# Gated cross-attention block followed by a top-2 mixture of experts

A Trainium2 kernel in raw Bass, and a series of changes to it. Each change is traced through the code, then its result is given.

The kernel takes 4096 rows of width 256 as 32 tiles of 128 and gives each engine its own program. `over_tiles` unrolls the first and last steps of each program and puts the middle rounds in a hardware loop. An attention pass leaves the residual rows in `X`. A shared-expert pass (`"sh"`) then normalises tiles into the eight slots of `x2` and `x2_row`, while the router runs between its steps and the Pool engine scatters rows by expert. An expert pass (`"ex"`) covers 72 row tiles, and a last pass (`"late"`) finishes the remaining shared-expert tiles while the vector engine combines the outputs. Only counted semaphores order the engines and DMAs, so most waits stand for a fixed number of increments per tile.

## The inputs

The reference program's inputs, by name, type and shape:

~~~text
x: float32 [64, 64, 256]
ctx_1024: float32 [64, 64, 128]
g_xattn: float32 [1]
g_ffn: float32 [1]
L0_xattn_Wq: float32 [256, 256]
L0_xattn_bq: float32 [256]
L0_xattn_Wk: float32 [128, 256]
L0_xattn_bk: float32 [256]
L0_xattn_Wv: float32 [128, 256]
L0_xattn_bv: float32 [256]
L0_xattn_Wkv_dca: float32 [128, 512]
L0_xattn_bkv_dca: float32 [512]
L0_xattn_qn_w: float32 [16]
L0_xattn_qn_b: float32 [16]
L0_xattn_kn_w: float32 [16]
L0_xattn_kn_b: float32 [16]
L0_xattn_kn_dca_w: float32 [16]
L0_xattn_kn_dca_b: float32 [16]
L0_xattn_Wo: float32 [256, 256]
L0_xattn_bo: float32 [256]
L0_ffn_gate_weight: float32 [8, 256]
L0_ffn_w_gate: float32 [8, 176, 256]
L0_ffn_w_up: float32 [8, 176, 256]
L0_ffn_w_down: float32 [8, 256, 176]
L0_ffn_sw_gate: float32 [352, 256]
L0_ffn_sw_up: float32 [352, 256]
L0_ffn_sw_down: float32 [256, 352]
~~~

## The kernel

This version passes the check below. Parts that the changes do not touch are left out, as marked.

~~~python
from contextlib import ExitStack
import concourse.bass as bass
from concourse import mybir
ALU = mybir.AluOpType
ACT = mybir.ActivationFunctionType
AX = mybir.AxisListType
F32 = mybir.dt.float32
F32R = mybir.dt.float32r
I32 = mybir.dt.int32
P = 128
def gated_cross_attention_and_moe(nc, a, out):
    T, D = a["x"].shape
    W = D + 2
    NS = 64
    NQ = T // NS
    NM, ND = 48, 16
    NK = NM + ND
    HD = 16
    H = D // HD
    NT = T // P
    DC = D // P
    G = P // 32
    LATE = 8
    NX = 8
    AHEAD_X = 6
    EARLY = 4
    NG = 8
    SCALE = float(HD) ** -0.5
    RSQRT_SEED = 0x5F3759DF
    E = a["gateT"].shape[1]
    EBITS = (E - 1).bit_length()
    F = 176
    FS = 2 * F
    NE = (2 * T + E * (P - 1)) // P
    NE += -NE % 8
    CUTS = {"sh": [(k, min(k + P, FS)) for k in range(0, FS, P)], "ex": [(k, min(k + P, F)) for k in range(0, F, P)]}
    CUTS["late"] = CUTS["sh"]
    with ExitStack() as ctx:
        def sb(name, shape, dt=F32):
            return ctx.enter_context(nc.sbuf_tensor(name, shape, dt))
        def pb(name, shape, dt=F32):
            return ctx.enter_context(nc.psum_tensor(name, shape, dt))
        def sem(name):
            return ctx.enter_context(nc.semaphore(name))
        ident = sb("ident", [P, P])
        proj = [sb(f"proj_{n}", [P, 8, D], F32R) for n in "hl"]
        WQ, WKM, WVM, WKD, WVD, WO = 0, 2, 3, 4, 5, 6
        rows_r = sb("rows_r", [64, 4 * D], F32R)
        masks_r = sb("masks_r", [64, P], F32R)
        vecs = sb("vecs", [P, 6])
        gates = sb("gates", [P, 2])
        tg = sb("tg", [P, 2])
        par_mask = sb("par_mask", [P, 2])
        kvec = sb("kvec", [P, 2, 4])
        csum = sb("csum", [P, 5, H])
        bsum = sb("bsum", [4, 2 * H])
        gateT = sb("gateT", [P, DC, E])
        e_idx = sb("e_idx", [P, E])
        tok_idx = sb("tok_idx", [P, NT])
        WALL = a["w_all"].shape[1]
        PIECE = 384
        NPIECE = WALL // PIECE
        w_all = [sb(f"w_all_{n}", [P, WALL], F32R) for n in "hl"]
        at = 0
        views = []
        for chunks, width in ((DC, E * 2 * F), (2, E * D), (DC, 2 * FS), (3, D)):
            views.append([w[:, at:at + chunks * width].rearrange("p (c n) -> p c n", c=chunks) for w in w_all])
            at += chunks * width
        gu, dn, sgu, sdn = views
        assert at == WALL and WALL % PIECE == 0 and NPIECE <= NT
        yTs = [sb(f"yT_{n}", [P, 2, 2, 2, NK], F32R) for n in "hl"]
        xTs = [sb(f"xT_{n}", [P, 2, DC, P], F32R) for n in "hl"]
        hTs = [sb(f"hT_{n}", [P, 2, 3, P], F32R) for n in "hl"]
        idx = sb("idx", [P, NX, 2], mybir.dt.uint32)
        dest = sb("dest", [P, 4, 1], mybir.dt.uint32)
        c15 = sb("c15", [P, 2 * H + 1])
        pad_row = sb("pad_row", [P, W])
        X = sb("X", [P, NT, D])
# ... lines 79 to 85 left out
        ARENA = 10 * 1024 + 992
        arena = sb("arena", [P, ARENA])
        used = [0]
        def take(*shape, dt=F32):
            n = 1
            for d in shape:
                n *= d
            at, used[0] = used[0], used[0] + n
            assert used[0] <= ARENA
            ap = arena[:, at:at + n]
            if dt != F32:
                ap = ap.bitcast(dt)
            names = "abcde"[:len(shape)]
            return ap.rearrange("p (" + " ".join(names) + ") -> p " + " ".join(names),
                                **dict(zip(names, shape))) if len(shape) > 1 else ap
        y_in = take(2, P)
        stage = take(2, PIECE)
        xn = take(2, D)
        sq = take(2 * D)
        NV = 2 * H + 1
# ... lines 106 to 110 left out
        qk = take(2, 2 * D)
        qT = take(2, DC, P)
        kT = take(2, DC * 2, 2, NK).rearrange("p b (c h) s k -> p b c h s k", c=DC)
        vbd = take(4, 2, H // 2, 2 * HD).rearrange("p b s j (h d) -> p b s j h d", h=2)
        S = take(2, G, 4, NK)
# ... lines 116 to 118 left out
        PT = take(G, DC, P)
# ... lines 120 to 226 left out
        def ge(eng, s, value):
            if not isinstance(value, int) or value > 0:
                eng.wait_ge(s, value)
        def settle(eng):
            eng.sem_inc(s_passed[eng], 1)
        def over_tiles(eng, step, n=NT, unroll=2, low=0, ahead=2, behind=1):
            first = max(unroll, -(-behind // unroll) * unroll)
            rounds = max(0, (n - ahead - first) // unroll)
            for i in range(low, min(first, n + max(behind, 2))):
                step(i, i % unroll)
            if rounds:
                with eng.Fori(first // unroll, first // unroll + rounds) as r:
                    for b in range(unroll):
                        step(r * unroll + b, b)
            for i in range(first + rounds * unroll, n + max(behind, 2)):
                step(i, i % unroll)
        def over_attention(eng, step):
            over_tiles(eng, step, NT, 4, -3, 4, behind=5)
        def passes(t, b, each, ring=4):
            return (t // ring) * each if isinstance(t, int) else (t - b) * (each // ring)
        def at_tile(ap, t, width=1):
            return ap[:, t * width:(t + 1) * width] if isinstance(t, int) else ap[:, bass.ds(t * width, width)]
        def real(t, n=NT):
            return not isinstance(t, int) or 0 <= t < n
        def heads(ap):
            return ap.rearrange("p (h d) -> p h d", d=HD)
        xs = nc.dram_tensor("rows_by_expert", [NE * P, W], F32, kind="Internal").ap()
        ys = nc.dram_tensor("outputs_by_token", [2 * T + 4 * P, D], F32, kind="Internal").ap()
        def row_tile(dram, t):
            return dram[t * P:(t + 1) * P] if isinstance(t, int) else dram[bass.ts(t, P)]
        bank = [pS[:, 0, :], pS[:, 1, :], pS[:, 2, :], pS[:, 3, :], pQK[:], pV[:],
                pT[:].rearrange("p a c n -> p (a c n)"), pCO[:]]
        def gate_up(k, b):
            if k != "ex":
                return bank[2 * b][:, 0:FS], bank[2 * b + 1][:, 0:FS]
            return bank[2 * b][:, 0:F], bank[2 * b][:, F:2 * F]
        p_xT, p_hT, p_y = bank[4], bank[5], bank[6]
        def with_more(step, after):
            def more(i, b):
                step(i, b)
                for f in after.get(i, ()) if isinstance(i, int) else ():
                    f()
            return more
        def ffn_pe(pe, k, n, after={}):
            U = 8
# ... lines 272 to 277 left out
            def load_expert(t, tb):
                if tb == 0:
                    r = t // 8
                    pe.reg_load(eight, te[0:1, r:r + 1] if isinstance(t, int) else te[0:1, bass.ds(r, 1)])
                pe.reg_alu(regs[tb % 4], eight, EBITS * tb, ALU.logical_shift_right)
                pe.reg_alu(regs[tb % 4], regs[tb % 4], (1 << EBITS) - 1, ALU.bitwise_and)
            def products(dst, pairs):
                last = len(pairs) - 1
                for m, ((xh, xl), (wh, wl)) in enumerate(pairs):
                    pe.matmul(dst, xh, wl, start=(m == 0), stop=False)
                    pe.matmul(dst, xl, wh, start=False, stop=False)
                    r = pe.matmul(dst, xh, wh, start=False, stop=(m == last))
                return r
            def step(i, b):
                b2, o = b % 2, 1 - b % 2
                def transpose_x(t, tb):
                    if k != "ex":
                        pe.wait_ge(s["x"], t + 1)
                        src = x2[:, tb, :] if k == "sh" else x2_late[:, tb % 4, :]
                    else:
                        r = tb % 4
                        pe.wait_ge(s_xs[r], passes(t, r, 16) + 16)
                        src = rows_in[:, r, :]
                    ge(pe, s["xl"], t)
                    for c in range(DC):
                        m = pe.transpose(p_xT[:, c * P:(c + 1) * P], src[:, c * P:(c + 1) * P], ident[:])
                    m.then_inc(s["xt"], 1)
                if isinstance(i, int) and i == 0:
                    transpose_x(0, 0)
                    if k == "ex":
# ... lines 308 to 316 left out
                if real(i, n):
                    pe.wait_ge(s["xl"], i + 1)
                    ge(pe, s["h"], i - 1)
                    x = [(xTs[0][:, b2, c, :], xTs[1][:, b2, c, :]) for c in range(DC)]
                    if k != "ex":
                        for m, dst in enumerate(gate_up(k, b2)):
                            r = products(dst, [(x[c], [w[:, c, m * FS:(m + 1) * FS] for w in sgu]) for c in range(DC)])
                    else:
                        e = pe.snap(regs[b % 4], min_val=0, max_val=E - 1)
                        cols = bass.ds(e * (2 * F), 2 * F)
                        r = products(bank[2 * b2][:, 0:2 * F], [(x[c], [w[:, c, cols] for w in gu]) for c in range(DC)])
                    r.then_inc(s["gu"], 1)
                if k == "ex" and real(i + 1, n):
                    load_expert(i + 1, (b + 1) % 8)
                if real(i - 2, n):
                    t = i - 2
                    pe.wait_ge(s["hl"], t + 1)
                    ge(pe, s["yd"], t)
                    h = [(hTs[0][0:k1 - k0, b2, m, :], hTs[1][0:k1 - k0, b2, m, :]) for m, (k0, k1) in enumerate(cuts)]
                    if k != "ex":
                        w = [[w[0:k1 - k0, m, :] for w in sdn] for m, (k0, k1) in enumerate(cuts)]
                    else:
                        e = pe.snap(regs[(b - 2) % 4], min_val=0, max_val=E - 1)
                        w = [[w[0:k1 - k0, m, bass.ds(e * D, D)] for w in dn] for m, (k0, k1) in enumerate(cuts)]
                    products(p_y[:, 0:D], list(zip(h, w))).then_inc(s["y"], 1)
            over_tiles(pe, with_more(step, after), n, U)
        def ffn_act(act, k, n):
            s, cuts = ffn[k], CUTS[k]
            def high_x(t, b):
                act.wait_ge(s["xt"], t + 1)
                ge(act, s["gu"], t - 1)
                act.activation(xTs[0][:, b].rearrange("p c n -> p (c n)"), p_xT[:, 0:D], ACT.Copy).then_inc(s["xh"], 1)
            def step(i, b):
                e, o = b % 2, 1 - b % 2
                if isinstance(i, int) and i == 0:
                    high_x(0, 0)
                if real(i + 1, n):
                    high_x(i + 1, o)
                if real(i - 1, n):
                    act.wait_ge(s["ht"], i)
                    ge(act, s["y"], i - 2)
                    for m, (k0, k1) in enumerate(cuts):
                        r = act.activation(hTs[0][0:k1 - k0, o, m, :], p_hT[0:k1 - k0, m * P:(m + 1) * P], ACT.Copy)
                    r.then_inc(s["hh"], 1)
                if real(i, n):
                    act.wait_ge(s["gu"], i + 1)
                    ge(act, s["h"], i - 1)
                    act.activation(sg[:, e, 0:cuts[-1][1]], gate_up(k, e)[0], ACT.Silu).then_inc(s["silu"], 1)
                if k == "ex" and real(i - 2, n):
                    act.wait_ge(s["y"], i - 1)
                    r = (b - 2) % 4
                    ge(act, s_ys[r], passes(i - 2, r, 16))
                    act.activation(y_sb[:, r, :], p_y[:, 0:D], ACT.Copy).then_inc(s["yd"], 1)
            over_tiles(act, step, n, 4)
        def ffn_dve(dve, k, n, make_x, after={}, makes=None):
            U = NX if k == "sh" else 4
            A = AHEAD_X if k == "sh" else 3
            s, cuts = ffn[k], CUTS[k]
            def goal(i):
                return min(i + A, max(i + 3, 2 * i - 1)) if i >= 0 else 2
            def rest_x(t, b):
                dve.wait_ge(s["xh"], t + 1)
                ge(dve, s["gu"], t - 1)
                dve.tensor_tensor(xTs[1][:, b].rearrange("p c n -> p (c n)"), p_xT[:, 0:D],
                                  xTs[0][:, b].rearrange("p c n -> p (c n)").bitcast(F32), ALU.subtract).then_inc(s["xl"], 1)
            def step(i, b):
                e, o = b % 2, 1 - b % 2
                if isinstance(i, int) and i == 0:
                    if make_x:
                        for t in range(3):
                            make_x(t, t)
                    rest_x(0, 0)
                if real(i + 1, n):
                    rest_x(i + 1, o)
                if real(i - 1, n):
                    dve.wait_ge(s["hh"], i)
                    ge(dve, s["y"], i - 2)
                    for m, (k0, k1) in enumerate(cuts):
                        r = dve.tensor_tensor(hTs[1][0:k1 - k0, o, m, :], p_hT[0:k1 - k0, m * P:(m + 1) * P],
                                              hTs[0][0:k1 - k0, o, m, :].bitcast(F32), ALU.subtract)
                    r.then_inc(s["hl"], 1)
                if real(i, n):
                    dve.wait_ge(s["silu"], i + 1)
                    ge(dve, s["ht"], i - 1)
                    w = cuts[-1][1]
                    dve.tensor_tensor(hid[:, e, 0:w], sg[:, e, 0:w], gate_up(k, e)[1], ALU.mult).then_inc(s["h"], 1)
                if make_x:
                    for t in range(goal(i - 1) + 1, goal(i) + 1) if isinstance(i, int) else (i + A,):
                        if real(t, makes or n):
                            make_x(t, (b + A) % U if not isinstance(t, int) else t % U)
                if k == "ex" and real(i, n):
                    dve.wait_ge(s_xs[b], passes(i, b, 16) + 16)
                    dve.tensor_scalar(rank_off[:, b:b + 1], rows_in[:, b, D + 1:W], at_tile(te_f, i), 1.0,
                                      ALU.not_equal, ALU.mult).then_inc(s_second, 1)
                    dve.tensor_scalar(pad_off[:, b:b + 1], rows_in[:, b, D + 1:W], -1.0, float(P * b),
                                      ALU.is_equal, ALU.mult).then_inc(s_second, 1)
                    dve.wait_ge(s_second, 2 * i + 2)
                    ge(dve, s_ys[b], passes(i, b, 16))
                    dve.scalar_tensor_tensor(out=dest[:, b, :], in0=rank_off[:, b:b + 1], scalar=rows_in[:, b, D:D + 1],
                                             in1=pad_off[:, b:b + 1], op0=ALU.add, op1=ALU.add).then_inc(s_dest, 1)
                if k != "ex" and real(i - 2, n):
                    t = i - 2 if k == "sh" else i - 2 + NT - LATE
                    dve.wait_ge(s["y"], i - 1)
                    dve.scalar_tensor_tensor(out=X[:, t, :], in0=p_y[:, 0:D], scalar=tg[:, 1:2], in1=X[:, t, :],
                                             op0=ALU.mult, op1=ALU.add).then_inc(s["yd"], 1)
            over_tiles(dve, with_more(step, after), n, U, ahead=A)
        def router(dve):
            count = [0]
            p_counts = bank[7].rearrange("p (n t e) -> p n t e", n=2, e=E)
            sums = {}
            def done(ins):
                count[0] += 1
                ins.then_inc(s_rs_, 1)
                dve.wait_ge(s_rs_, count[0])
            def over_e(v):
                return v.unsqueeze(2).broadcast_to([P, NT, E])
            def over_t(v):
                return v.unsqueeze(1).broadcast_to([P, NT, E])
            def exponents():
                dve.wait_ge(s_lg, NT)
                dve.tensor_copy(token_e1[:, :, 0], tok_idx[:])
                p_lg = p_logits.rearrange("p (t e) -> p t e", e=E)
                done(dve.tensor_reduce(r1, p_lg, AX.X, ALU.max))
                dve.tensor_tensor(lg, p_lg, over_e(r1), ALU.subtract).then_inc(s_rx, 1)
            def choose():
                dve.wait_ge(s_re, 1)
                done(dve.tensor_reduce(r1, lg, AX.X, ALU.add))
                done(dve.reciprocal(r1, r1))
                done(dve.tensor_tensor(lg, lg, over_e(r1), ALU.mult))
                e1 = token_e1[:, :, 1]
                for w, oh, e in ((w1, oh1, e1), (w2, oh2, r2)):
                    done(dve.tensor_reduce(w, lg, AX.X, ALU.max))
                    done(dve.tensor_tensor(cand, lg, over_e(w), ALU.is_lt))
                    done(dve.scalar_tensor_tensor(out=cand, in0=cand, scalar=float(E), in1=over_t(e_idx[:]), op0=ALU.mult, op1=ALU.add))
                    done(dve.tensor_reduce(e, cand, AX.X, ALU.min))
                    done(dve.tensor_tensor(oh, over_t(e_idx[:]), over_e(e), ALU.is_equal))
# ... lines 453 to 456 left out
            def weights():
                done(dve.tensor_tensor(wsum, w1, w2, ALU.add))
                done(dve.tensor_scalar(wsum, wsum, 1e-20, None, ALU.add))
                done(dve.reciprocal(wsum, wsum))
                done(dve.tensor_tensor(w1, w1, wsum, ALU.mult))
                done(dve.tensor_tensor(w2, w2, wsum, ALU.mult))
            def prefix():
                dve.wait_ge(s_cnt, 1)
                done(dve.tensor_copy(cumA, p_counts[:, 1]))
                src, dst, d = cumA, cumB, 1
                while d < NT:
                    done(dve.tensor_copy(dst[:, 0:d, :], src[:, 0:d, :]))
                    done(dve.tensor_tensor(dst[:, d:NT, :], src[:, d:NT, :], src[:, 0:NT - d, :], ALU.add))
                    src, dst, d = dst, src, 2 * d
                done(dve.tensor_tensor(pfx, src, p_counts[:, 0], ALU.add))
                done(dve.tensor_tensor(pfx, pfx, p_counts[:, 1], ALU.subtract))
                sums["tiles"] = src
# ... lines 474 to 489 left out
            def positions():
                for oh, pf in ((oh1, pos1f), (oh2, pos2f)):
                    done(dve.tensor_tensor(cand, oh, pfx, ALU.mult))
                    done(dve.tensor_reduce(pf, cand, AX.X, ALU.add))
                dve.tensor_copy(pos[:, :, 0], pos1f)
                dve.tensor_copy(pos[:, :, 1], pos2f).then_inc(s_pos, 1)
            def tile_experts():
                dve.wait_ge(s_tri, 4 * 16)
                a_ = sums["ends"]
                done(dve.tensor_tensor(ge_end, j_idx.unsqueeze(2).broadcast_to([P, NE, E]),
                                       a_.unsqueeze(1).broadcast_to([P, NE, E]), ALU.is_ge))
                done(dve.tensor_reduce(te_f, ge_end, AX.X, ALU.add))
                done(dve.tensor_scalar(te_f, te_f, float(E - 1), None, ALU.min))
                done(dve.tensor_tensor(ge_end[:, :, 0], te_f, place_value, ALU.mult))
                done(dve.tensor_reduce(te8, ge_end[:, :, 0].rearrange("p (r m) -> p r m", m=8), AX.X, ALU.add))
                dve.tensor_copy(te, te8).then_inc(s_te, 1)
            return exponents, choose, prefix, starts, positions, weights, tile_experts
        N_W, N_K = 9 * 16, 4 * 16
        Q = NT // 4
        @block.sync
        def _(sp):
            def load_y(t, b):
                if real(t):
                    ge(sp, s_y, t - 1)
                    src = a["ctxT"][:, bass.ts(t, P)] if not isinstance(t, int) else a["ctxT"][:, t * P:(t + 1) * P]
                    sp.dma_start(y_in[:, b, :], src).then_inc(s_yl[b], 16)
# ... lines 516 to 553 left out
            def load_rows(j, b):
                if real(j, NE):
                    ge(sp, ffn["ex"]["xt"], j - 3)
                    ge(sp, s_dest, j - 3)
                    sp.dma_start(rows_in[:, b, :], row_tile(xs, j)).then_inc(s_xs[b], 16)
            def expert_io(i, b):
                load_rows(i + 3, (b + 3) % 4)
# ... lines 561 to 565 left out
            def load_outputs(t, b):
                if real(t):
                    ge(sp, s_os[b], passes(t, b, 16, NG))
                    both_ranks = ys[0:2 * T, :].rearrange("(t r) d -> t (r d)", r=2)
                    sp.dma_start(g[:, b].rearrange("p r d -> p (r d)"), row_tile(both_ranks, t)).then_inc(s_g[b], 16)
            def store_out(t, b):
                if real(t):
                    sp.wait_ge(s_cmb, t + 1)
                    sp.dma_start(row_tile(out, t), g[:, b, 1, :]).then_inc(s_os[b], 16)
            AHEAD = NG - 2
            def combine_io(i, b):
                load_outputs(i + AHEAD, (b + AHEAD) % NG)
                store_out(i, b)
# ... lines 579 to 586 left out
        def _(pool):
# ... lines 588 to 631 left out
            def normalise(t, b):
                pool.wait_ge(s_rd, t + 1)
                for n, (k0, k1) in enumerate(((0, NM), (NM, NK))):
                    p = S[:, b, :, :, k0:k1].rearrange("p g c k -> p (g c) k")
                    r = den[:, b, n, :].unsqueeze(2).broadcast_to([P, H, k1 - k0])
                    pool.tensor_tensor(p, p, r, ALU.mult).then_inc(s_nm, 1)
            def step(i, b):
                even, odd = b % 2, (b + 1) % 2
                if real(i + 3):
                    spread_y(i + 3, odd)
                if real(i + 2, NT + 5):
                    newton(i + 2, even)
                if real(i):
                    normalise(i, even)
                if real(i, NPIECE):
                    pool.wait_ge(s_high, i + 1)
                    settle(pool)
                    pool.tensor_tensor(at_tile(w_all[1], i, PIECE), stage[:, even, :],
                                       at_tile(w_all[0], i, PIECE).bitcast(F32), ALU.subtract).then_inc(s_split, 1)
            over_attention(pool, step)
            pool.wait_ge(s_zf, 16)
            pool.wait_ge(s_pos, 1)
            def places(i, b):
                pool.tensor_copy(idx[:, b, :], pos[:, i, :]).then_inc(s_idx, 1)
                return [bass.IndirectOffsetOnAxis(ap=idx[:, b, n:n + 1], axis=0) for n in range(2)]
            def scatter(i, b):
                if real(i):
                    ge(pool, s_sc1[b], passes(i, b, 32, NX))
                    settle(pool)
                    to = places(i, b)
                    pool.wait_ge(s_idx, i + 1)
                    pool.wait_ge(ffn["sh"]["x"], i + 1)
                    settle(pool)
                    for n in range(2):
                        pool.indirect_dma_start(xs, to[n], x2_row[:, b, :], None).then_inc(s_sc1[b], 16)
            over_tiles(pool, scatter, unroll=NX)
            def scatter_back(i, b):
                if real(i, NE):
                    pool.wait_ge(s_dest, i + 1)
                    pool.wait_ge(ffn["ex"]["yd"], i + 1)
                    settle(pool)
                    to = bass.IndirectOffsetOnAxis(ap=dest[:, b, 0:1], axis=0)
                    pool.indirect_dma_start(ys, to, y_sb[:, b, :], None).then_inc(s_ys[b], 16)
            over_tiles(pool, scatter_back, NE, 4)
        @block.scalar
        def _(act):
            act.wait_ge(s_w, N_W)
            act.activation(masks_r[:], row_masks, ACT.Copy)
            act.wait_ge(s_cen, 1)
            act.wait_ge(s_zero, 2)
            act.activation(rows_r[0:4, :], rows, ACT.Copy).then_inc(s_rh, 1)
            for n in range(2):
                act.activation(proj[0][:, 4 * n:4 * n + 4], w_in[:, 4 * n:4 * n + 4], ACT.Copy).then_inc(s_wh, 1)
            act.wait_ge(s_st, 1)
            act.activation(rstd1[:, 0:Q], rstd1[:, 0:Q], ACT.Sqrt).then_inc(s_rt, 1)
            def step(i, b):
                even, odd = b % 2, (b + 1) % 2
                if real(i + 2):
                    t = i + 2
# ... lines 691 to 693 left out
                    ge(act, s_tq, t - 1)
                    act.activation(qk[:, even, :], pQK[:], ACT.Copy).then_inc(s_raw, 1)
                if real(i):
                    act.wait_ge(s_mx, 2 * (i + 1))
                    act.activation(S[:, even], S[:, even], ACT.Exp, scale=SCALE).then_inc(s_ex, 1)
                if real(i - 1):
                    t = i - 1
                    act.wait_ge(s_pt, t + 1)
                    ge(act, s_pv, t)
                    act.activation(PT.rearrange("p g c n -> p g (c n)"), p_pt, ACT.Copy).then_inc(s_pe, 1)
                if real(i + 1):
                    t = i + 1
                    act.wait_ge(s_tq, t + 1)
                    ge(act, s_sc, t - 1)
                    act.activation(qT[:, odd].rearrange("p c n -> p (c n)"), pT[:, 0].rearrange("p c n -> p (c n)"),
                                   ACT.Identity, scale=vecs[:, 0:1], bias=vecs[:, 1:2])
                    for par in range(2):
                        for n, (k0, k1) in enumerate(((0, NM), (NM, NK))):
                            m = act.activation(
                                kT[:, odd, :, par, :, k0:k1],
                                pT[:, 1].rearrange("p c (s k) -> p c s k", s=2)[:, :, :, k0:k1],
                                ACT.Identity, scale=kvec[:, par, 2 * n:2 * n + 1], bias=kvec[:, par, 2 * n + 1:2 * n + 2])
                    m.then_inc(s_qe, 1)
                if real(i - 1):
                    t = i - 1
                    act.wait_ge(s_pv, t + 1)
                    ge(act, s_wo, t - 1)
                    act.activation(hTs[0][:, odd, 0:DC], p_c, ACT.Copy).then_inc(s_ch, 1)
                if real(i, NPIECE):
                    n = (i - even) * 8 + 16 if not isinstance(i, int) else (i // 2 + 1) * 16
                    act.wait_ge(s_ws[even], n)
                    settle(act)
                    act.activation(at_tile(w_all[0], i, PIECE), stage[:, even, :], ACT.Copy).then_inc(s_high, 1)
                if real(i + 3) or real(i - 4):
                    if real(i - 4):
                        act.wait_ge(s_t2, i - 3)
                        if real(i + 3):
                            act.wait_ge(s_tx, i + 4)
                        ge(act, s_lg, i - 4)
                        act.activation(x2aT.rearrange("p c n -> p (c n)"), pT[:, 1].rearrange("p c n -> p (c n)"),
                                       ACT.Copy).then_inc(s_e2, 1)
                if real(i + 3):
                    t = i + 3
                    act.wait_ge(s_tx, t + 1)
                    ge(act, s_pqk, t - 1)
                    act.activation(xTs[0][:, odd].rearrange("p c n -> p (c n)"), p_x, ACT.Copy).then_inc(s_xh, 1)
                if real(i + 2):
                    t = i + 2
                    act.wait_ge(s_proj, t + 1)
                    ge(act, s_pv, t - 3)
                    pairs = p_v.rearrange("p (j h d) -> p j h d", h=2, d=HD)
                    for s in range(2):
                        for par in range(2):
                            m = act.activation(vbd[64 * par:64 * par + 64, (b + 2) % 4, s, :, par, :],
                                               pairs[64 * s:64 * s + 64, :, par, :], ACT.Copy)
                    m.then_inc(s_vev, 1)
            def attention(i, b):
                step(i, b)
                if isinstance(i, int) and i == -1:
                    act.wait_ge(s_st, 2)
                    act.activation(rstd1[:, Q:NT], rstd1[:, Q:NT], ACT.Sqrt).then_inc(s_rt, 1)
                    act.activation(tg[:], gates[:], ACT.Tanh).then_inc(s_tg, 1)
            over_attention(act, attention)
            act.wait_ge(s_rx, 1)
            act.activation(lg, lg, ACT.Exp).then_inc(s_re, 1)
            ffn_act(act, "sh", NT - LATE)
            ffn_act(act, "ex", NE)
            ffn_act(act, "late", LATE)
        @block.tensor
        def _(pe):
            def parts(dst, pairs, bias=None):
                for m, ((xh, xl), (wh, wl)) in enumerate(pairs):
                    pe.matmul(dst, xh, wl, start=(m == 0), stop=False)
                    pe.matmul(dst, xl, wh, start=False, stop=False)
                    pe.matmul(dst, xh, wh, start=False, stop=False)
                return pe.matmul(dst, masks_r[:], rows_r[:, bias * D:(bias + 1) * D], start=False, stop=True)
            def project(t, b):
                pe.wait_ge(s_xl, t + 1)
                pe.wait_ge(s_y, t + 1)
                ge(pe, s_raw, t)
                w = lambda n: [p[:, n, :] for p in proj]
                x = [[p[:, b, c, :] for p in xTs] for c in range(DC)]
                y = [[p[:, b, n].rearrange("p s k -> p (s k)") for p in yTs] for n in range(2)]
                parts(pQK[:, 0:D], [(x[c], w(WQ + c)) for c in range(DC)], 0)
                parts(pQK[:, D:2 * D], [(y[0], w(WKM)), (y[1], w(WKD))], 1).then_inc(s_pqk, 1)
            def project_v(t, b):
                ge(pe, s_vev, t)
                y = [[p[:, b, n].rearrange("p s k -> p (s k)") for p in yTs] for n in range(2)]
                parts(p_v, [(y[n], [p[:, w, :] for p in proj]) for n, w in enumerate((WVM, WVD))], 2).then_inc(s_proj, 1)
            def step(i, b):
                even, odd = b % 2, (b + 1) % 2
                if real(i):
                    pe.wait_ge(s_qe, i + 1)
                    ge(pe, s_mx, 2 * i)
                    ge(pe, s_pe, i - 1)
                    for c in range(DC):
                        for s in range(2):
                            for g in range(G):
# ... lines 792 to 797 left out
                if real(i - 2):
                    t = i - 2
                    pe.wait_ge(s_cl, t + 1)
                    parts(p_o, [([h[:, even, c] for h in hTs], [p[:, WO + c, :] for p in proj]) for c in range(DC)],
                          3).then_inc(s_wo, 1)
                if real(i - 1):
                    t = i - 1
# ... lines 805 to 807 left out
                    for g in range(G):
                        for c in range(DC):
                            m = pe.transpose(p_pt[:, g, c * P:(c + 1) * P],
                                             S[:, odd, g, 2 * c:2 * c + 2, :].rearrange("p h k -> p (h k)"), ident[:])
                    m.then_inc(s_pt, 1)
                if real(i + 1):
# ... lines 814 to 823 left out
                if real(i - 1):
# ... lines 825 to 827 left out
                    for s in range(2):
                        for c in range(DC):
                            for g in range(G):
                                m = pe.matmul(p_c[32 * g:32 * g + 32, c, 64 * s:64 * s + 64],
                                              vbd[:, (b - 1) % 4, s, G * c + g].rearrange("p h d -> p (h d)"),
                                              PT[:, g, c, 64 * s:64 * s + 64], start=True, stop=True)
                    m.then_inc(s_pv, 1)
                if real(i - 5):
                    pe.wait_ge(s_e2, i - 4)
# ... lines 837 to 862 left out
            def counts():
                pe.wait_ge(s_oh, 1)
                pe.wait_ge(s_tri, 4 * 16)
                flat = both.rearrange("p t e -> p (t e)")
                pe.matmul(bank[7][:, 0:NT * E], tri, flat, start=True, stop=True)
                pe.matmul(bank[7][:, NT * E:2 * NT * E], ones, flat, start=True, stop=True).then_inc(s_cnt, 1)
# ... lines 869 to 873 left out
        def _(dve):
# ... lines 875 to 889 left out
            def ln1_stats(n):
                dve.wait_ge(s_x[n], 16)
                for t in range(n * Q, (n + 1) * Q):
                    m = dve.bn_stats(st1[:, t, :], X[:, t, :])
                m.then_inc(s_bn, 1)
                dve.wait_ge(s_bn, n + 1)
                for t in range(n * Q, (n + 1) * Q):
                    m = dve.bn_aggr(mv1[:, t, :], st1[:, t, :])
                m.then_inc(s_mv, 1)
            def ln1_var(k0, k1):
                dve.tensor_scalar(rstd1[:, k0:k1], mv1[:, k0:k1, 1], 1e-5, None, ALU.add).then_inc(s_st, 1)
# ... lines 901 to 913 left out
            def norm_x(t, b):
                ge(dve, s_tx, t - 1)
                dve.tensor_scalar(xn[:, b, :], X[:, t, :], mv1[:, t, 0:1], at_tile(rstd1, t),
                                  ALU.subtract, ALU.mult).then_inc(s_xn, 1)
            def variances(t, b):
# ... lines 919 to 933 left out
                dve.tensor_scalar(seed[:, b, :], seed[:, b, :], -0.5, float(RSQRT_SEED), ALU.mult, ALU.add).then_inc(s_var, 1)
            def step(i, b):
                even, odd = b % 2, (b + 1) % 2
                if real(i):
# ... lines 938 to 947 left out
                if real(i + 1):
                    t = i + 1
                    dve.wait_ge(s_rs, t + 1)
                    dve.wait_ge(s_raw, t + 1)
                    dve.tensor_tensor(heads(qk[:, odd, :]), heads(qk[:, odd, :]),
                                      ya[:, odd, 0:2 * H].unsqueeze(2).broadcast_to([P, 2 * H, HD]), ALU.mult).then_inc(s_qk, 1)
                if real(i - 2):
                    t = i - 2
                    dve.wait_ge(s_wo, t + 1)
                    ge(dve, s_xw[b % 2], passes(t, b % 2, 16, 2))
                    dve.scalar_tensor_tensor(out=xm[:, even, :], in0=p_o, scalar=tg[:, 0:1], in1=X[:, t, :],
# ... lines 959 to 961 left out
                if real(i - 4):
# ... lines 963 to 966 left out
                    ge(dve, s_t2, t)
                    dve.tensor_scalar(rstd2[:, t:t + 1] if isinstance(t, int) else rstd2[:, bass.ds(t, 1)],
                                      ya[:, odd, 2 * H:], 1.0, None, ALU.mult)
                    dve.tensor_scalar(x2a, X[:, t, :], mv2[:, t, 0:1], ya[:, odd, 2 * H:],
                                      ALU.subtract, ALU.mult).then_inc(s_n2, 1)
                if real(i):
# ... lines 973 to 981 left out
                if real(i - 2):
                    t = i - 2
                    dve.wait_ge(s_res, t + 1)
                    dve.bn_stats(st2[:, even, :], xm[:, even, :]).then_inc(s_b2, 1)
                if real(i - 1) or real(i - 2):
                    if real(i - 2):
                        dve.wait_ge(s_b2, i - 1)
                    if real(i - 1):
                        dve.wait_ge(s_ch, i)
                        dve.tensor_tensor(hTs[1][:, odd, 0:DC], p_c, hTs[0][:, odd, 0:DC].bitcast(F32),
                                          ALU.subtract).then_inc(s_cl, 1)
                    if real(i - 2):
                        dve.bn_aggr(mvr[:, even, :], st2[:, even, :]).then_inc(s_mvr, 1)
                if real(i + 3):
                    dve.wait_ge(s_xh, i + 4)
                    dve.tensor_tensor(xTs[1][:, odd].rearrange("p c n -> p (c n)"), p_x,
                                      xTs[0][:, odd].rearrange("p c n -> p (c n)").bitcast(F32), ALU.subtract).then_inc(s_xl, 1)
                if real(i - 3):
                    dve.wait_ge(s_mvr, i - 2)
                    dve.tensor_scalar(mv2[:, i - 3, :], mvr[:, odd, :], 1.0, None, ALU.mult).then_inc(s_l2, 1)
            dve.memset(var, 1.0).then_inc(s_v1, 1)
            dve.wait_ge(s_v1, 1)
            norm_x(0, 0)
            def attention(i, b):
                step(i, b)
                if isinstance(i, int) and i < 0:
                    ln1_stats(i + 4)
                if isinstance(i, int) and i == -1:
                    dve.wait_ge(s_mv, 4)
                    ln1_var(Q, NT)
                if isinstance(i, int) and i == 0:
                    dve.wait_ge(s_rt, 2)
                    dve.reciprocal(rstd1[:, Q:NT], rstd1[:, Q:NT]).then_inc(s_r1, 1)
                    dve.wait_ge(s_r1, 2)
                    dve.wait_ge(s_tg, 1)
            over_attention(dve, attention)
            dve.wait_ge(s_k, N_K)
            def norm_2(i, b, x2=x2):
                return dve.tensor_scalar(x2[:, b, :], X[:, i, :], mv2[:, i, 0:1],
                                         rstd2[:, i:i + 1] if isinstance(i, int) else rstd2[:, bass.ds(i, 1)],
                                         ALU.subtract, ALU.mult)
            def x2_again(i, b):
                ge(dve, ffn["sh"]["xt"], i - NX + 1)
                ge(dve, s_sc1[b], passes(i, b, 32, NX))
                m = norm_2(i, b)
                if not isinstance(i, int) or i >= EARLY:
                    m = dve.tensor_scalar(x2_row[:, b, D:W], token_e1[:, i, :], 1.0, None, ALU.mult)
                m.then_inc(ffn["sh"]["x"], 1)
            exponents, choose, prefix, starts, positions, weights, tile_experts = router(dve)
            exponents()
            ffn_dve(dve, "sh", NT - LATE, x2_again, makes=NT,
                    after={0: [choose], 1: [prefix], 2: [starts], 3: [positions], 4: [weights], 6: [tile_experts]})
            for i in range(NT - LATE + 2 + AHEAD_X, NT):
                x2_again(i, i % NX)
            ffn_dve(dve, "ex", NE, None)
            dve.tensor_scalar(w1, w1, tg[:, 1:2], None, ALU.mult).then_inc(s_o1, 1)
            dve.tensor_scalar(w2, w2, tg[:, 1:2], None, ALU.mult).then_inc(s_o1, 1)
            dve.wait_ge(s_o1, 2)
            def combine(i, b):
                if real(i):
                    dve.wait_ge(s_g[b], passes(i, b, 16, NG) + 16)
                    dve.scalar_tensor_tensor(out=g[:, b, 0, :], in0=g[:, b, 0, :], scalar=at_tile(w1, i), in1=X[:, i, :],
                                             op0=ALU.mult, op1=ALU.add).then_inc(s_o1, 1)
                    dve.wait_ge(s_o1, i + 3)
                    dve.scalar_tensor_tensor(out=g[:, b, 1, :], in0=g[:, b, 1, :], scalar=at_tile(w2, i), in1=g[:, b, 0, :],
                                             op0=ALU.mult, op1=ALU.add).then_inc(s_cmb, 1)
            def x2_of_late(t, b):
                ge(dve, ffn["late"]["xt"], t - 3)
                norm_2(t + NT - LATE, b, x2_late).then_inc(ffn["late"]["x"], 1)
            each = (NT - LATE) // LATE
            ffn_dve(dve, "late", LATE, x2_of_late,
                    after={n: [lambda t=t: combine(t, t % NG) for t in range(n * each, (n + 1) * each)] for n in range(LATE)})
            for t in range(NT - LATE, NT):
                combine(t, t % NG)
def layout(np, i):
    f = lambda n: np.asarray(i[n])
    T, D = 4096, 256
    HD = 16
    wkv = np.concatenate([f("L0_xattn_Wk"), f("L0_xattn_Wv")], axis=1).reshape(128, 16, 2, HD)
    bkv = np.concatenate([f("L0_xattn_bk"), f("L0_xattn_bv")]).reshape(16, 2, HD)
    wd = f("L0_xattn_Wkv_dca").reshape(128, 2, 16, HD)
    bd = f("L0_xattn_bkv_dca").reshape(2, 16, HD)
    flat = lambda w: np.ascontiguousarray(w.reshape(w.shape[0], -1))
# ... lines 1065 to 1074 left out
    vec = [np.tile(f("L0_xattn_" + n), 8) for n in ("qn_w", "qn_b", "kn_w", "kn_b", "kn_dca_w", "kn_dca_b")]
    par = (np.arange(128) // HD % 2)
    def lay(w):
        k = w.shape[0]
        w = np.concatenate([w, np.zeros((-k % 128,) + w.shape[1:], w.dtype)])
        return np.ascontiguousarray(w.reshape(-1, 128, *w.shape[1:]).swapaxes(0, 1)).reshape(128, -1)
# ... lines 1081 to 1085 left out
    return {
# ... lines 1087 to 1095 left out
        "e_idx": np.tile(np.arange(8, dtype=np.float32), (128, 1)),
        "place_value": np.tile(8.0 ** (np.arange(72) % 8), (128, 1)).astype(np.float32),
        "tok_idx": 2 * np.arange(T, dtype=np.float32).reshape(32, 128).T,
        "pad": np.stack([2 * T - 1 + np.arange(128), np.full(128, -1)], axis=1).astype(np.float32),
        "j_idx": np.tile(np.arange(72, dtype=np.float32), (128, 1)),
    }
def kernel(**inputs):
# ... lines 1103 to 1107 left out
    for name, array in layout(_np, inputs).items():
        array = _np.ascontiguousarray(array)
        arrays[f"in_{name}_dram"] = array
        aps[name] = nc.dram_tensor(f"in_{name}_dram", array.shape, mybir.dt.from_np(array.dtype), kind="ExternalInput").ap()
    out = nc.dram_tensor("out_dram", (4096, 256), F32, kind="ExternalOutput").ap()
# ... lines 1113 to 1116 left out
~~~

## The check

Each version is built for the chip and then run in the instruction-level simulator with its race detector on. The run must end, and the outputs must be finite and agree with the reference within bounds. A version can fail by a data race (a PSUM bank conflict among them), a semaphore race, a deadlock, NaN or inf, wrong values, a read of memory that it has not written, or a refusal by the build. The simulator fills memory that was never written with NaN and refuses most reads of bytes that still belong to an earlier tile.

## Change 1, to the kernel above

~~~diff
--- before.py
+++ after.py
@@ -22,7 +22,7 @@
     G = P // 32
     LATE = 8
     NX = 8
-    AHEAD_X = 6
+    AHEAD_X = 5
     EARLY = 4
     NG = 8
     SCALE = float(HD) ** -0.5
@@ -383,7 +383,7 @@
                 e, o = b % 2, 1 - b % 2
                 if isinstance(i, int) and i == 0:
                     if make_x:
-                        for t in range(3):
+                        for t in range(A):
                             make_x(t, t)
                     rest_x(0, 0)
                 if real(i + 1, n):
~~~

`AHEAD_X` goes from 6 to 5, and the first step of `ffn_dve` makes `A` tiles up front instead of three. Two things are to be checked: whether `token_e1` is written before any `x2_again` call that copies it into `x2_row`, and whether the up-front tiles and the ranges from `goal` together raise `ffn["sh"]["x"]` exactly once per tile.

`exponents` writes `token_e1[:, :, 0]`; the other column, `e1`, is written by `choose`, which `with_more` runs after step 0. `A` is 5 in the `"sh"` pass, so `range(A)` reaches tile 4, for which `i >= EARLY` holds. Its copy into `x2_row[:, b, D:W]` takes an expert number not yet computed. That is a fault, but nothing consumes it: step 1 makes tile 4 again after `choose`, and `scatter` starts only behind `pool.wait_ge(s_pos, 1)`.

`goal(-1)` is still 2, so steps 0 to 3 make tiles 3, 4, 5 and 6, the first two for a second time. Five increments up front and these four bring `ffn["sh"]["x"]` to 9 with only seven tiles made. `positions` then raises `s_pos`, which covers tiles 0 to 6. `scatter` for tile 7 waits for `i + 1`, 8, and passes, yet tile 7 is written in step 4, since `goal(4)` is 7. No line orders that vector write before the DMA's read of slot 7 of `x2_row`. This is a data race, and on a chip it can send whatever slot 7 held before tile 7.

Verdict: it fails with a data race.

Result: the version failed with a data race.

~~~text
RaceCondition: Single-core race (core 0)
READ(arena) without proper synchronization with prior op WRITE(arena) which is DVE instruction #896, but this READ is only synchronized with DVE instructions through #890. The current op is SDMA packets on SWDGE queue 0 (qPoolDynamic) engines 0,1,2,3,4,5,6,7,8,9,10,11,12,13,14,15 (#14 on engine 0).
Prior Instruction I-8687 : DVE TensorScalarPtr out=[dt.float32@arena_set+4238:[[11232, 128], [1, 256]]] in=[dt.float32@X_set+1792:[[8192, 128], [1, 256]], dt.float32@mv2_set+14:[[64, 128], [1, 1]], dt.float32@rstd2_set+7:[[32, 128], [1, 1]]] op0=AluOpType.subtract reverse0=False op1=AluOpType.mult reverse1=False apply_transpose=False is_tensor_scalar_addr=False is_scalar_tensor_tensor=False is_tensor_tensor_scan=False negate_second_output=False 
[cut]
~~~

## Change 2, to the kernel above

~~~diff
--- before.py
+++ after.py
@@ -20,9 +20,9 @@
     NT = T // P
     DC = D // P
     G = P // 32
-    LATE = 8
+    LATE = 4
     NX = 8
-    AHEAD_X = 6
+    AHEAD_X = 5
     EARLY = 4
     NG = 8
     SCALE = float(HD) ** -0.5
~~~

`LATE` goes from 8 to 4, so four more tiles move into the `"sh"` pass, and `AHEAD_X` goes from 6 to 5. Two things are to be checked: whether `goal` and the trailing `x2_again` loop still make every tile up to `NT` exactly once, and whether the `"late"` pass, with `each` now 7, combines every tile once after its shared-expert update of `X`.

With `n` at 28 and `A` at 5, `over_tiles` unrolls steps 0 to 7, gives `Fori` (28 - 5 - 8) // 8, one round, and unrolls steps 16 to 29. `goal` over steps 0 to 7 is 3, 4, 5, 6, 7, 9, 11, 12, so the first part ends at tile 12. The round makes `i + A`, tiles 13 to 20, and step 16 starts at `goal(15) + 1`, 21. Step 26 makes tile 31; later indices fail `real(t, makes or n)`. The trailing loop starts at 28 + 2 + 5 = 35 and is empty, so each tile is made once.

The `"sh"` pass updates `X` for `i - 2` from 0 to 27. The `"late"` pass has no round; its steps 2 to 5 update tiles 28 to 31. `after` puts seven combines on each of steps 0 to 3, tiles 0 to 27, and the closing loop takes 28 to 31 after step 5. `s_o1` holds 2 from the scalings plus one per combine, so `i + 3` names each combine's own first product. Every tile is combined once, behind its update.

Verdict: it passes the check.

Result: the version passed the check.

## Change 3, on top of change 2

~~~diff
--- before.py
+++ after.py
@@ -400,10 +400,8 @@
                     ge(dve, s["ht"], i - 1)
                     w = cuts[-1][1]
                     dve.tensor_tensor(hid[:, e, 0:w], sg[:, e, 0:w], gate_up(k, e)[1], ALU.mult).then_inc(s["h"], 1)
-                if make_x:
-                    for t in range(goal(i - 1) + 1, goal(i) + 1) if isinstance(i, int) else (i + A,):
-                        if real(t, makes or n):
-                            make_x(t, (b + A) % U if not isinstance(t, int) else t % U)
+                if make_x and real(i + 3, makes or n):
+                    make_x(i + 3, (b + 3) % U)
                 if k == "ex" and real(i, n):
                     dve.wait_ge(s_xs[b], passes(i, b, 16) + 16)
                     dve.tensor_scalar(rank_off[:, b:b + 1], rows_in[:, b, D + 1:W], at_tile(te_f, i), 1.0,
~~~

`ffn_dve` drops the `goal` schedule and makes one tile per step, always tile `i + 3`. Two things are to be checked: whether the three initial tiles and the steps of the `"sh"` pass together make every tile up to `NT` exactly once in its right slot, and whether the waits of `x2_again` on `s_sc1` and `ffn["sh"]["xt"]` can always be met under the new order.

Three calls make tiles 0 to 2, and step `i` then makes tile `i + 3`. With `n` at 28 the steps run from 0 to 29, and `real(i + 3, makes or n)` with `makes` 32 ends the making at step 28, tile 31. The one `Fori` round, steps 8 to 15, makes tiles 11 to 18. Slot `(b + 3) % U` is the tile modulo 8 in both kinds of step. The trailing loop starts at 28 + 2 + 5 = 35, past `NT`, so each tile is made once in its slot. Tile 4, the first with `i >= EARLY`, falls to step 1, after `choose`.

For tile `i + 3`, `x2_again` wants `xt` at `i - 4`; `rest_x(i + 1, o)` earlier in the step already needed `xh` at `i + 2`, which follows `xt` at `i + 2`. Step 28 wants 24, and all 28 are transposed by then. Tile 8 falls to step 5 and wants `s_sc1[0]` at 32; `positions` raised `s_pos` after step 3. In general the scatter of tile `i - 5` needs `x` at `i - 4`, raised long before. No wait depends on a later vector step.

Verdict: it passes the check.

Result: the version passed the check.

## Change 4, on top of change 2

~~~diff
--- before.py
+++ after.py
@@ -383,7 +383,7 @@
                 e, o = b % 2, 1 - b % 2
                 if isinstance(i, int) and i == 0:
                     if make_x:
-                        for t in range(3):
+                        for t in range(A):
                             make_x(t, t)
                     rest_x(0, 0)
                 if real(i + 1, n):
~~~

The first step of `ffn_dve` makes `A` tiles before `rest_x(0, 0)`, five in the `"sh"` pass, where it made three. Two things are to be checked: whether each count of `ffn["sh"]["x"]` stands for one distinct tile once the ranges from `goal` follow, and whether every `token_e1` column that `x2_again` reads has been written by `choose` at that point.

Five calls raise `ffn["sh"]["x"]` to 5 before `rest_x(0, 0)`. The ranges that follow do not know of this: `goal(-1)` returns 2, and `goal(0)` to `goal(4)` are 3, 4, 5, 6, 7. Steps 0 and 1 therefore make tiles 3 and 4 again, each with its own `m.then_inc(ffn["sh"]["x"], 1)`. After step 3 the count is 9, while only tiles 0 to 6 exist.

The Pool engine's `scatter` starts behind `s_pos`, raised by `positions` after step 3, which shields tiles 5 and 6 from the surplus. For tile 7, `pool.wait_ge(ffn["sh"]["x"], i + 1)` asks for 8 and passes at once, but `x2_again` writes tile 7 in step 4. The DMA's read of slot 7 of `x2_row` is unordered against that write: a data race that on a chip can scatter whatever slot 7 held before tile 7.

`choose` runs after step 0, so the up-front call for tile 4, where `i >= EARLY`, copies a `token_e1` column not yet written. This second fault stays hidden: step 1 rewrites tile 4 before any scatter can start.

Verdict: it fails with a data race.

Result: the version failed with a data race.

~~~text
RaceCondition: Single-core race (core 0)
READ(arena) without proper synchronization with prior op WRITE(arena) which is DVE instruction #896, but this READ is only synchronized with DVE instructions through #890. The current op is SDMA packets on SWDGE queue 0 (qPoolDynamic) engines 0,1,2,3,4,5,6,7,8,9,10,11,12,13,14,15 (#14 on engine 0).
Prior Instruction I-8395 : DVE TensorScalarPtr out=[dt.float32@arena_set+4238:[[11232, 128], [1, 256]]] in=[dt.float32@X_set+1792:[[8192, 128], [1, 256]], dt.float32@mv2_set+14:[[64, 128], [1, 1]], dt.float32@rstd2_set+7:[[32, 128], [1, 1]]] op0=AluOpType.subtract reverse0=False op1=AluOpType.mult reverse1=False apply_transpose=False is_tensor_scalar_addr=False is_scalar_tensor_tensor=False is_tensor_tensor_scan=False negate_second_output=False 
[cut]
~~~

## Change 5, on top of change 2

~~~diff
--- before.py
+++ after.py
@@ -22,7 +22,7 @@
     G = P // 32
     LATE = 4
     NX = 8
-    AHEAD_X = 5
+    AHEAD_X = 6
     EARLY = 4
     NG = 8
     SCALE = float(HD) ** -0.5
@@ -1031,7 +1031,7 @@
             exponents()
             ffn_dve(dve, "sh", NT - LATE, x2_again, makes=NT,
                     after={0: [choose], 1: [prefix], 2: [starts], 3: [positions], 4: [weights], 6: [tile_experts]})
-            for i in range(NT - LATE + 2 + AHEAD_X, NT):
+            for i in range(NT - LATE + 5, NT):
                 x2_again(i, i % NX)
             ffn_dve(dve, "ex", NE, None)
             dve.tensor_scalar(w1, w1, tg[:, 1:2], None, ALU.mult).then_inc(s_o1, 1)
~~~

`AHEAD_X` returns to 6 with `LATE` at 4, and the trailing `x2_again` loop now starts at `NT - LATE + 5`. Two things are to be checked: whether `ffn_dve` and the trailing loop together make every tile up to `NT` exactly once, and whether a lead of six tiles in the `Fori` rounds reuses `x2` and `x2_row` slots only after their readers finish.

With `n` at 28 and `A` at 6, `over_tiles` finds (28 - 6 - 8) // 8, one round. `goal` over steps 0 to 7 is 3, 4, 5, 6, 7, 9, 11, 13, following the three initial tiles. The round, steps 8 to 15, makes tiles 14 to 21, step 16 starts at 22, and step 25 makes tile 31. Steps 26 to 29 find no real tile. The trailing loop starts at 33 and is empty, so every tile is made exactly once.

Tile `t` takes slot `t % 8`, last held by `t - 8`. `ge(dve, ffn["sh"]["xt"], i - NX + 1)` asks for `t - 7` transposes, which include that tile. `s_sc1[b]` must hold 32 per earlier tile of the slot, two scatters of 16; in the round `passes` gives (14 - 6) * 4 = 32 for tile 14 and 64 for tile 16. The Pool engine waits on the same count before its next pair, so tiles never mix. Step `i` of the round reuses the slot of tile `i - 2`, whose scatter needs `x` at only `i - 1`, and tile 8 falls to step 5, after `positions`. Both readers have finished, and no wait is circular.

Verdict: it passes the check.

Result: the version passed the check.
